# A change to a kernel

A Trainium2 kernel in Tile. Each change is traced through the code before it is run; then its result is given, and at the end why.

## The inputs

From the reference program:

~~~python
kernel_name = 'mk_seq_preln_d4_jaxref_r8_2dfd1f'
~~~

The reference program's inputs, by name, type and shape:

~~~text
L0_attn_x: float32 [4, 1024, 128]
L0_attn_Wq: float32 [128, 128]
L0_attn_Wk: float32 [128, 128]
L0_attn_Wv: float32 [128, 128]
L0_attn_Wb: float32 [128, 8]
L0_attn_ln_w: float32 [128]
L0_attn_ln_b: float32 [128]
L0_ffn_W1: float32 [128, 512]
L0_ffn_b1: float32 [512]
L0_ffn_quantum_phases: float32 [512]
L0_ffn_quantum_weights_real: float32 [512]
L0_ffn_quantum_weights_imag: float32 [512]
L0_ffn_W2: float32 [512, 128]
L0_ffn_b2: float32 [128]
L1_attn_W_Q: float32 [128, 128]
L1_attn_W_KV: float32 [128, 256]
L1_attn_W1: float32 [128, 128]
L1_attn_b1: float32 [128]
L1_attn_W2: float32 [128, 128]
L1_attn_b2: float32 [128]
L1_ffn_gate_w: float32 [128, 8]
L1_ffn_gate_b: float32 [8]
L1_ffn_expert_w: float32 [8, 128, 128]
L1_ffn_expert_b: float32 [8, 128]
L2_attn_Wq: float32 [128, 128]
L2_attn_bq: float32 [128]
L2_attn_Wk: float32 [128, 128]
L2_attn_bk: float32 [128]
L2_attn_Wv: float32 [128, 1024]
L2_attn_bv: float32 [1024]
L2_attn_gamma: float32 [128]
L2_attn_beta: float32 [128]
L2_ffn_W_r: float32 [128, 128]
L2_ffn_W_k: float32 [128, 128]
L2_ffn_W_v: float32 [128, 128]
L2_ffn_mu_r: float32 [128]
L2_ffn_mu_k: float32 [128]
L3_attn_q_w: float32 [128, 128]
L3_attn_k_w: float32 [128, 128]
L3_attn_v_w: float32 [128, 128]
L3_attn_out_w: float32 [128, 128]
L3_attn_out_b: float32 [128]
L3_ffn_w_gate: float32 [8, 128]
L3_ffn_w1: float32 [8, 128, 64]
L3_ffn_w2: float32 [8, 64, 128]
L3_ffn_w3: float32 [8, 128, 64]
L3_ffn_sw1: float32 [128, 128]
L3_ffn_sw2: float32 [128, 128]
L3_ffn_sw3: float32 [128, 128]
L3_ffn_expert_bias: float32 [8]
~~~

## The kernel

This version passes the check below. Parts that the changes do not touch are left out, as marked.

~~~python
import math
from contextlib import ExitStack
import concourse.bass as bass
import concourse.tile as tile
from concourse import mybir
from concourse._compat import with_exitstack
from concourse.masks import make_identity
F32 = mybir.dt.float32
AF = mybir.ActivationFunctionType
ALU = mybir.AluOpType
AX = mybir.AxisListType
PSUM = bass.MemoryType.PSUM
P = 128
NB, SEQ, D = 4, 1024, 128
TPB = SEQ // P
NT = NB * TPB
# ... lines 17 to 19 left out
STEP = 0.001 * 2.0 / (NB * D)
LAYERS = (0, 1, 2, 3, 4, 5, 6, 7)
class Net:
    def __init__(self, ctx, tc, w, out):
        self.tc, self.nc, self.w, self.out = tc, tc.nc, w, out
        nc = self.nc
        self.ctx = ctx
        self.const = ctx.enter_context(tc.tile_pool(name="const", bufs=1))
        self.x = self.const.tile([P, NT, D], F32, tag="x", name="x")
        self.xnT = self.const.tile([P, NB * SEQ], F32, tag="xnT", name="xnT")
        self.ident = self.const.tile([P, P], F32, tag="ident", name="ident")
        make_identity(nc, self.ident)
        self.ones = self.const.tile([P, P], F32, tag="ones", name="ones")
        nc.vector.memset(self.ones, 1.0)
        self.eps = self.const.tile([P, 1], F32, tag="eps", name="eps")
        nc.vector.memset(self.eps, EPS)
        xv = w["L0_attn_x"].rearrange("b (i p) d -> p (b i) d", p=P)
        for b in range(NB):
            nc.sync.dma_start(self.x[:, b * TPB : (b + 1) * TPB, :], xv[:, b * TPB : (b + 1) * TPB, :])
    def load(self, tag, src, shape):
        t = self.const.tile(shape, F32, tag=tag, name=tag)
        self.nc.sync.dma_start(t, src)
# ... lines 42 to 56 left out
    def stats(self, pool, src, n):
        nc = self.nc
        mv = pool.tile([P, n, 2], F32, tag="mv", name="mv")
        for i in range(n):
            st = pool.tile([P, 6], F32, tag="st", name="st", bufs=4)
            nc.vector.bn_stats(st, src[:, i, :])
            nc.vector.bn_aggr(mv[:, i, :], st)
        rs = pool.tile([P, n], F32, tag="rs", name="rs")
        nc.scalar.activation(rs, mv[:, :, 1], AF.Sqrt, bias=self.eps)
        nc.vector.reciprocal(rs, rs)
        return mv, rs
    def norm(self, pool, dst, src, mv, rs, i):
        self.nc.vector.tensor_scalar(dst, src, mv[:, i, 0:1], rs[:, i : i + 1], ALU.subtract, ALU.mult)
    def layernorm(self, twice=None, steps=None):
        nc, tc = self.nc, self.tc
        with tc.tile_pool(name="ln", bufs=2) as pool, tc.tile_pool(name="ln_ps", bufs=4, space=PSUM) as ps:
            for b in range(NB):
# ... lines 74 to 78 left out
                if twice is not None:
# ... lines 80 to 84 left out
                for q in range(TPB // 4):
                    tp = ps.tile([P, 4, P], F32, tag="tp", name="tp")
                    for i in range(4):
                        nc.tensor.transpose(tp[:, i, :], xn[:, 4 * q + i, :], self.ident)
                    dst = self.tok(b * TPB + 4 * q, 512)
                    src = tp.rearrange("p a b -> p (a b)")
                    if steps is not None:
                        n = 512 // steps
                        dst = self.xnT.rearrange("p (c b i) -> p c b i", b=NB, i=steps)[:, n * q : n * q + n, b, :]
                        src = src.rearrange("p (c i) -> p c i", i=steps)
                    if twice is not None:
                        nc.vector.tensor_scalar(dst, src, twice[0], twice[1], ALU.mult, ALU.add)
                    else:
                        nc.scalar.copy(dst, src)
# ... lines 99 to 107 left out
    def l0_attn(self):
        nc, tc = self.nc, self.tc
        wkvb, wq, ln_w, ln_b = self.l0
        H, HD, C = 8, 16, 32
        NS, LAG = SEQ // C, 11
        PARTS = (0, 7, 11, 14, 16, 18, 21, 25, 31)
        mm = nc.tensor.matmul
        tok = self.xnT.rearrange("p (c r) -> p c r", r=P)
        with ExitStack() as c_:
            one = c_.enter_context(tc.tile_pool(name="dn1", bufs=1))
            two = c_.enter_context(tc.tile_pool(name="dn2", bufs=2))
            dram = c_.enter_context(tc.tile_pool(name="dnd", bufs=1, space=bass.MemoryType.DRAM))
            ld = dram.tile([NS, NB, H, C, C], F32, tag="ld", name="ld")
            td = dram.tile([NS, NB, H, C, C], F32, tag="td", name="td")
# ... lines 122 to 142 left out
            nc.vector.tensor_copy(pick, self.ident.rearrange("p (j v) -> p j v", j=4)[:, :, 0:HD])
            for S in Ss:
                nc.vector.tensor_scalar_mul(
                    S.rearrange("p g b (j v) -> p (g b) j v", j=4),
                    self.ident.rearrange("p (j v) -> p j v", j=4)[:, :, HD:].unsqueeze(1).to_broadcast([P, 2 * NB, 4, HD]),
# ... lines 148 to 166 left out
            with tc.tile_pool(name="dnl", bufs=NB) as ln, tc.tile_pool(name="dnp", bufs=3, space=PSUM) as pp_, tc.tile_pool(
                name="dnx", bufs=2, space=PSUM
            ) as ps:
                st = [self.stats(ln, self.x[:, b * TPB : (b + 1) * TPB, :], TPB) for b in range(NB)]
                for i in range(TPB):
                    c4 = slice(4 * i, 4 * i + 4)
                    tp = ps.tile([P, NB, P], F32, tag="tp", name="tp")
                    for b in range(NB):
                        xn = ln.tile([P, D], F32, tag="xn", name="xn")
                        self.norm(ln, xn, self.x[:, b * TPB + i, :], *st[b], i)
                        nc.tensor.transpose(tp[:, b, :], xn, self.ident)
                    nc.scalar.copy(
                        tok[:, c4].rearrange("p c (b t) -> p b c t", b=NB), tp.rearrange("p b (c t) -> p b c t", c=4)
                    )
                    for c in (4 * i, 4 * i + 2):
                        c2 = slice(c, c + 2)
                        pp = pp_.tile([P, 2, 512], F32, tag="pp", name="pp")
                        for j in range(2):
                            mm(pp[:, j, 0:264], lhsT=tok[:, c + j], rhs=wkvb, start=True, stop=True)
                        sg = two.tile([P, 2, 136], F32, tag="sg", name="sg")
                        nc.scalar.activation(sg, pp[:, :, 128:264], AF.Sigmoid)
                        v = two.tile([P, 2, D], F32, tag="v", name="v")
                        nc.vector.tensor_mul(v, pp[:, :, 128:256], sg[:, :, 0:128])
                        nc.scalar.copy(vk[:, c2, :, 0:HD], pp[:, :, 0:128].rearrange("p c (h d) -> p c h d", h=H))
# ... lines 191 to 196 left out
                        sq = two.tile(sh, F32, tag="sq", name="sq")
                        nc.gpsimd.tensor_mul(sq, vk[:, c2, :, 0:HD], vk[:, c2, :, 0:HD])
                        nc.vector.tensor_reduce(rn[:, c2, :], sq, axis=AX.X, op=ALU.add)
# ... lines 200 to 203 left out
            ptp = c_.enter_context(tc.tile_pool(name="dnt", bufs=1, space=PSUM))
# ... lines 205 to 209 left out
            for g in range(2):
                mm(sp[:, g].rearrange("p a b -> p (a b)"), lhsT=z[:, 0:P], rhs=z, start=g == 0, stop=True, skip_group_check=True)
            kT, qs, Ls, Ts, late = {}, {}, {}, {}, {}
            def score(w, r):
                sc = psc.tile([P, 4, 512], F32, tag="sc", name="sc")
                for g in range(2):
                    for j in range(4):
                        hr = slice(32 * j, 32 * j + 32)
                        mm(sc[:, j, g * P : g * P + P], lhsT=w[hr, g, :], rhs=r[hr, g, :], start=True, stop=True)
                return sc[:, :, 0 : 2 * P].rearrange("p j (g t) -> p j g t", g=2)
            def flip(c):
# ... lines 221 to 223 left out
                tp = ptp.tile([P, 2, 2, P], F32, tag="tp", name="tp")
                for i, t in enumerate((kn, vk[:, c])):
                    for g in range(2):
                        nc.tensor.transpose(
                            tp[:, i, g, :], t[:, 4 * g : 4 * g + 4, :].rearrange("p a b -> p (a b)"), self.ident
                        )
                kt = two.tile([P, 2, P], F32, tag="kt", name="kt", bufs=LAG + 3)
                nc.scalar.copy(kt, tp[:, 0])
                bt = two.tile([P, 2, P], F32, tag="bt", name="bt", bufs=3)
                nc.scalar.copy(bt, tp[:, 1])
                kT[c] = (kt, bt)
            def gram(c):
                kt, bt = kT[c]
                sc = score(kt, bt)
                kk = two.tile([P, H, P], F32, tag="kk", name="kk")
                nc.scalar.copy(kk.rearrange("p (j g) t -> p j g t", g=2), sc)
                for b in range(NB):
                    r = slice(C * b, C * b + C)
                    nc.sync.dma_start(ld[c, b].rearrange("h s t -> s h t"), kk[r, :, r])
                if c % 4 == 3:
                    Ls[c // 4] = L = two.tile([P, C, C], F32, tag="L", name="L")
                    nc.sync.dma_start(L, ld[c - 3 : c + 1].rearrange("c b h s t -> (c b h) s t"))
            def solve(n, part):
# ... lines 247 to 258 left out
                if part == 7:
                    nc.sync.dma_start(td[4 * n : 4 * n + 4].rearrange("c b h s t -> (c b h) s t"), T)
            def fetch(c):
                tb = tbs[c % len(tbs)]
                for b in range(NB):
                    r = slice(C * b, C * b + C)
                    nc.sync.dma_start(tb[r, :, r], td[c, b].rearrange("h s t -> s h t"))
            def query(n):
                qs[n] = qp = two.tile([P, 4, 2, P], F32, tag="qp", name="qp")
                pq = psc.tile([P, 4, 512], F32, tag="sc", name="pq")
                for g in range(2):
                    mm(
# ... lines 271 to 273 left out
                    nc.scalar.copy(qp[:, :, g, :], pq[:, g, :].rearrange("p (c t) -> p c t", c=4))
            def apply(c):
                tb = tbs[c % len(tbs)]
                wp = psm.tile([P, 2, P], F32, tag="sm", name="wp")
                for g in range(2):
                    for j in range(4):
                        mm(
# ... lines 281 to 284 left out
                nc.scalar.copy(wu, wp)
                return wu
            def with_state(out, w, g):
                for b in range(NB):
                    r = slice(C * b, C * b + C)
                    mm(out[r, g, :], lhsT=w[:, g, r], rhs=Ss[c % 2][:, g, b, :], start=True, stop=True)
            def attend(c):
                sc = score(kT[c][0], qs[c // 4][:, c % 4])
# ... lines 293 to 297 left out
                del kT[c]
                return mt
            def norm(n):
                o = two.tile([P, NB, D], F32, tag="on", name="on")
# ... lines 302 to 311 left out
            for slot in range(-LAG - 1, NS + 6):
# ... lines 313 to 315 left out
                if 0 <= c < NS:
                    mt = late.pop(c)
                    up = psm.tile([P, 2, 64], F32, tag="sm", name="up")
                    for g in range(2):
                        with_state(up, wus.pop(c) if g else wus[c], g)
# ... lines 321 to 338 left out
                if 0 <= c < NS:
                    oT = psm.tile([P, 2, P], F32, tag="sm", name="oT")
                    for g in range(2):
                        for j in range(4):
                            mm(
# ... lines 344 to 347 left out
                    nc.scalar.copy(ot, oT)
                    for g in range(2):
                        mm(
# ... lines 351 to 354 left out
                    if c + 1 < NS:
                        for j in range(4):
                            r, d = slice(32 * j, 32 * j + HD), slice(HD * j, HD * j + HD)
                            nc.scalar.copy(Ss[(c + 1) % 2][r, :, :, d], sp[r, :, :, d])
                    op = psm.tile([P, 2, 64], F32, tag="sm", name="op")
                    for g in range(2):
                        with_state(op, qs[c // 4][:, c % 4], g)
                        mm(
# ... lines 363 to 366 left out
                    nc.scalar.copy(o, op.rearrange("p g d -> p (g d)"))
# ... lines 368 to 372 left out
                if 0 <= c + LAG < NS:
                    gram(c + LAG)
# ... lines 375 to 378 left out
    def l0_ffn_load(self):
        W2 = self.w["L0_ffn_W2"]
        self.f0 = dict(
            W1=self.mat("L0_ffn_W1"),
            W2=self.load("L0_ffn_W2", W2.rearrange("(c p) d -> p c d", p=P), [P, 4, D]),
# ... lines 384 to 387 left out
    def turns(self, pool, r, shape):
        nc = self.nc
        n = pool.tile(shape, F32, tag="rnd", name="rnd")
        nc.vector.tensor_scalar(n, r, MAGIC, MAGIC, ALU.add, ALU.subtract)
        nc.vector.tensor_sub(r, r, n)
    def l0_ffn(self):
# ... lines 394 to 398 left out
        with tc.tile_pool(name="f0", bufs=2) as two, tc.tile_pool(name="f0c", bufs=1) as one, tc.tile_pool(
            name="f0h", bufs=4, space=PSUM
        ) as ph, tc.tile_pool(name="f0o", bufs=2, space=PSUM) as po:
            ang = one.tile([P, 3, NF], F32, tag="ang", name="ang")
            nc.vector.tensor_scalar_mul(ang[:, 1, :], f["th"], INV)
            nc.vector.tensor_scalar(ang[:, 2, :], f["th"], INV, 0.25, ALU.mult, ALU.add)
            nc.vector.scalar_tensor_tensor(ang[:, 0, :], f["b1"], 0.1, f["th"], ALU.mult, ALU.add)
            nc.vector.tensor_scalar_mul(ang[:, 0, :], ang[:, 0, :], INV)
            self.turns(one, ang, [P, 3, NF])
            sc = one.tile([P, 2, NF], F32, tag="sc", name="sc")
            nc.scalar.activation(sc, ang[:, 1:3, :], AF.Sin, scale=TWO_PI)
            co = one.tile([P, NF], F32, tag="co", name="co")
            nc.vector.tensor_mul(co, sc[:, 1, :], f["wr"])
            nc.vector.tensor_mul(sc[:, 0, :], sc[:, 0, :], f["wi"])
            nc.vector.tensor_add(co, co, sc[:, 0, :])
            nc.vector.scalar_tensor_tensor(co, co, 0.1, f["wi"], ALU.mult, ALU.mult)
            for n in range(NB * SEQ // 512):
                act = two.tile([P, NF, 512], F32, tag="act", name="act")
                for c in range(NF):
                    hp = ph.tile([P, 512], F32, tag="hp", name="hp")
                    nc.tensor.matmul(
                        hp, lhsT=f["W1"][:, c * P : (c + 1) * P], rhs=self.tok(4 * n, 512), start=True, stop=True
                    )
                    r = two.tile([P, 512], F32, tag="r", name="r")
                    nc.vector.tensor_scalar(r, hp, 0.1 * INV, ang[:, 0, c : c + 1], ALU.mult, ALU.add)
                    self.turns(two, r, [P, 512])
                    s = two.tile([P, 512], F32, tag="s", name="s")
                    nc.scalar.activation(s, r, AF.Sin, scale=TWO_PI)
                    nc.vector.scalar_tensor_tensor(s, s, co[:, c : c + 1], hp, ALU.mult, ALU.add)
                    nc.scalar.activation(act[:, c, :], s, AF.Relu, bias=f["b1"][:, c : c + 1])
                for i in range(4):
                    op = po.tile([P, D], F32, tag="op", name="op")
                    for c in range(NF):
                        nc.tensor.matmul(
                            op, lhsT=act[:, c, i * P : (i + 1) * P], rhs=f["W2"][:, c, :], start=c == 0, stop=False
                        )
                    nc.tensor.matmul(op, lhsT=self.ones[0:1, :], rhs=f["b2"], start=False, stop=True)
                    self.add_x(4 * n + i, op)
    def l1_attn_load(self):
        wb1 = self.const.tile([P, 129], F32, tag="wb1", name="wb1")
        wb2 = self.const.tile([P, 257], F32, tag="wb2", name="wb2")
        self.l1_weights(wb1, wb2)
        self.l1 = (wb1, wb2, self.mat("L1_attn_W_KV"), self.mat("L1_attn_W_Q"))
    def l1_weights(self, wb1, wb2):
        nc = self.nc
        nc.sync.dma_start(wb1[:, 0:128], self.w["L1_attn_W1"])
        nc.sync.dma_start(wb1[:, 128:129], self.w["L1_attn_b1"].unsqueeze(1))
        nc.sync.dma_start(wb2[:, 0:128], self.w["L1_attn_W2"])
        nc.sync.dma_start(wb2[:, 128:256], self.w["L1_attn_W2T"])
        nc.sync.dma_start(wb2[:, 256:257], self.w["L1_attn_b2"].unsqueeze(1))
    def l1_attn(self):
        nc, tc = self.nc, self.tc
        wb1, wb2, wkv, wq = self.l1
        W1, B1 = wb1[:, 0:128], wb1[:, 128:129]
        W2, B2 = wb2[:, 0:128], wb2[:, 256:257]
        self.layernorm()
        with ExitStack() as c_:
            one = c_.enter_context(tc.tile_pool(name="l1c", bufs=1))
            two = c_.enter_context(tc.tile_pool(name="l1", bufs=2))
            kT = one.tile([P, SEQ, NB], F32, tag="kT", name="kT")
            vT = one.tile([P, SEQ, NB], F32, tag="vT", name="vT")
            with tc.tile_pool(name="l1p", bufs=4, space=PSUM) as ps:
                for n in range(NB * SEQ // 512):
                    b, s = n // 2, (n % 2) * 512
                    for dst, cols in ((kT, slice(0, 128)), (vT, slice(128, 256))):
                        pp = ps.tile([P, 512], F32, tag="pp", name="pp")
                        nc.tensor.matmul(pp, lhsT=wkv[:, cols], rhs=self.tok(4 * n, 512), start=True, stop=True)
                        if dst is kT:
                            nc.vector.tensor_copy(dst[:, s : s + 512, b], pp)
                        else:
                            nc.scalar.copy(dst[:, s : s + 512, b], pp)
            bad = self.l1_rounds(one, kT, vT)
            many = nc.values_load(bad[0:1, 0:1], min_val=0, max_val=1)
            with tc.If(many > 0):
                self.l1_steps(kT, vT)
        with tc.tile_pool(name="l1o", bufs=2) as two, tc.tile_pool(name="l1q", bufs=2, space=PSUM) as ps:
            b2p = ps.tile([1, D], F32, tag="b2p", name="b2p", bufs=1)
            nc.tensor.transpose(b2p, B2, self.ident)
            b2r = two.tile([1, D], F32, tag="b2r", name="b2r", bufs=1)
            nc.scalar.copy(b2r, b2p)
            for n in range(NB * SEQ // 512):
                qp = ps.tile([P, 512], F32, tag="qp", name="qp")
                nc.tensor.matmul(qp, lhsT=wq, rhs=self.tok(4 * n, 512), start=True, stop=True)
                q = two.tile([P, 512], F32, tag="q", name="q")
# ... lines 483 to 492 stand in the diff
                    nc.tensor.matmul(op, lhsT=self.ones[0:1, :], rhs=b2r, start=False, stop=True)
                    self.add_x(4 * n + i, op)
    def l1_rounds(self, keep, kT, vT):
        nc, tc = self.nc, self.tc
# ... lines 497 to 503 stand in the diff
        with ExitStack() as c_:
            one = c_.enter_context(tc.tile_pool(name="rdc", bufs=1))
            two = c_.enter_context(tc.tile_pool(name="rd", bufs=2))
            php = c_.enter_context(tc.tile_pool(name="rdh", bufs=2, space=PSUM))
            pyp = c_.enter_context(tc.tile_pool(name="rdy", bufs=1, space=PSUM))
            ptr = c_.enter_context(tc.tile_pool(name="rdt", bufs=2, space=PSUM))
            pgr = c_.enter_context(tc.tile_pool(name="rdg", bufs=2, space=PSUM))
            mask = one.tile([P, P], F32, tag="mask", name="mask")
            nc.gpsimd.memset(mask, -STEP)
            nc.gpsimd.affine_select(
# ... lines 514 to 539 stand in the diff
                for dst, src in ((moved, d), (size, new)):
# ... lines 541 to 631 stand in the diff
            cp = ptr.tile([1, 1], F32, tag="tr", name="cp")
            mm(cp, lhsT=kept, rhs=self.ones[:, 0:1], start=True, stop=True)
            nc.vector.tensor_scalar(bad, cp, float(2 * NC * P) - 0.5, None, ALU.is_lt)
        return bad
    def l1_steps(self, kT, vT):
        nc, tc = self.nc, self.tc
        wb1, wb2 = self.l1[:2]
        CH = 16
        self.l1_weights(wb1, wb2)
        with tc.tile_pool(name="stc", bufs=1) as one, tc.tile_pool(name="st", bufs=2) as two, tc.tile_pool(
            name="sts", bufs=1, space=PSUM
        ) as ps:
            with tc.For_i(0, SEQ, CH) as i:
                kc = one.tile([P, CH, NB], F32, tag="kc", name="kc")
                nc.vector.tensor_copy(kc, kT[:, bass.ds(i, CH), :])
                vc = one.tile([P, CH, NB], F32, tag="vc", name="vc")
                nc.vector.tensor_copy(vc, vT[:, bass.ds(i, CH), :])
                for j in range(CH):
                    self.l1_step(ps, two, kc[:, j, :], vc[:, j, :])
    def l1_step(self, ps, sb, k, v):
        nc = self.nc
        wb1, wb2 = self.l1[:2]
        W1, B1 = wb1[:, 0:128], wb1[:, 128:129]
        W2, W2T, B2, W2TB = wb2[:, 0:128], wb2[:, 128:256], wb2[:, 256:257], wb2[:, 128:257]
        def t4(tag):
            return sb.tile([P, NB], F32, tag=tag, name=tag)
        def step(w, u):
            nc.vector.scalar_tensor_tensor(w, u, -STEP, w, ALU.mult, ALU.add)
        hp = ps.tile([P, NB], F32, tag="hp", name="hp")
        nc.tensor.matmul(hp, lhsT=W1, rhs=k, start=True, stop=True)
        s = t4("s")
        nc.scalar.activation(s, hp, AF.Sigmoid, bias=B1)
        a = t4("a")
        nc.vector.scalar_tensor_tensor(a, hp, B1, s, ALU.add, ALU.mult)
        yp = ps.tile([P, NB], F32, tag="yp", name="yp")
        nc.tensor.matmul(yp, lhsT=W2, rhs=a, start=True, stop=True)
        g = t4("g")
        nc.vector.scalar_tensor_tensor(g, s, -1.0, a, ALU.add, ALU.mult)
        nc.vector.tensor_sub(g, s, g)
        dy = t4("dy")
        nc.vector.scalar_tensor_tensor(dy, yp, B2, v, ALU.add, ALU.subtract)
        rp = ps.tile([NB, 4, P], F32, tag="rp", name="rp")
        rows = sb.tile([NB, 4, 129], F32, tag="rows", name="rows")
        nc.vector.memset(rows, 1.0)
        for i, t in enumerate((a, g, dy, k)):
            nc.tensor.transpose(rp[:, i, :], t, self.ident)
        nc.scalar.copy(rows[:, :, 0:P], rp)
        ar, gr, dr, kr = (rows[:, i, 0:P] for i in range(4))
        dp = ps.tile([NB, P], F32, tag="dp", name="dp")
        nc.tensor.matmul(dp, lhsT=dy, rhs=W2T, start=True, stop=True)
        dh = sb.tile([NB, P], F32, tag="dh", name="dh")
        nc.vector.tensor_mul(dh, dp, gr)
        u1 = ps.tile([P, P], F32, tag="u1", name="u1")
        nc.tensor.matmul(u1, lhsT=kr, rhs=dh, start=True, stop=True)
        step(W1, u1)
        ub = ps.tile([P, 1], F32, tag="ub", name="ub")
        nc.tensor.matmul(ub, lhsT=dh, rhs=self.ones[0:NB, 0:1], start=True, stop=True)
        step(B1, ub)
        u2 = ps.tile([P, P], F32, tag="u2", name="u2")
        nc.tensor.matmul(u2, lhsT=ar, rhs=dr, start=True, stop=True)
        step(W2, u2)
        u3 = ps.tile([P, 129], F32, tag="u3", name="u3")
        nc.tensor.matmul(u3, lhsT=dr, rhs=rows[:, 0, :], start=True, stop=True)
        step(W2TB, u3)
    def l1_ffn_load(self):
        ew = self.w["L1_ffn_expert_w"]
        self.f1 = (
            self.mat("L1_ffn_gate_w"), self.spread("L1_ffn_gate_b"),
            self.load("L1_ffn_expert_w", ew.rearrange("e d f -> d e f"), [D, 8, D]),
            self.mat("L1_ffn_expert_b"),
        )
    def gates(self, pool, psum, w, bias):
        nc, E = self.nc, 8
        gp = psum.tile([P, NT, E], F32, tag="gp", name="gp", bufs=1)
        for t in range(NT):
            nc.tensor.matmul(gp[:, t, :], lhsT=self.tok(t), rhs=w, start=True, stop=True)
        g = pool.tile([P, NT, E], F32, tag="g", name="g")
        if bias is None:
            nc.vector.tensor_copy(g, gp)
        else:
            nc.vector.tensor_add(g, gp, bias.unsqueeze(1).to_broadcast([P, NT, E]))
        r = pool.tile([P, NT], F32, tag="gr", name="gr")
# ... lines 714 to 717 left out
        nc.vector.tensor_reduce(r, g, axis=AX.X, op=ALU.add)
# ... lines 719 to 721 left out
    def l1_ffn(self):
        nc, tc = self.nc, self.tc
        gw, gb, ew, eb = self.f1
        E = 8
        self.layernorm()
        with tc.tile_pool(name="f1c", bufs=1) as one, tc.tile_pool(name="f1", bufs=3) as two, tc.tile_pool(
            name="f1p", bufs=2, space=PSUM
        ) as ps:
# ... lines 730 to 734 left out
            nc.vector.tensor_reduce(sm, g, axis=AX.X, op=ALU.add)
# ... lines 736 to 740 left out
            for t in range(NT):
                tp = ps.tile([E, P], F32, tag="tp", name="tp", bufs=1)
                nc.tensor.transpose(tp, g[:, t, :], self.ident)
                gT = two.tile([E, P], F32, tag="gT", name="gT")
                nc.scalar.copy(gT, tp)
# ... lines 746 to 748 left out
                for h in range(2):
                    ep = ps.tile([P, 4, D], F32, tag="ep", name="ep")
                    nc.tensor.matmul(
                        ep.rearrange("p a b -> p (a b)"), lhsT=self.tok(t),
                        rhs=ew[:, 4 * h : 4 * h + 4, :].rearrange("p a b -> p (a b)"), start=True, stop=True,
                    )
                    for j in range(4):
                        e = 4 * h + j
                        nc.vector.scalar_tensor_tensor(
                            self.x[:, t, :], ep[:, j, :], g[:, t, e : e + 1], self.x[:, t, :], ALU.mult, ALU.add
                        )
    def padded(self, pool, tag, src, H, HD):
# ... lines 761 to 763 left out
        nc.gpsimd.tensor_copy(t[:, :, 0:HD], src.rearrange("p (h d) -> p h d", h=H))
        return t
    def attention(self, H, HD, scale, weights, prepare, finish, last=False):
        nc, tc = self.nc, self.tc
        G = H // 4
# ... lines 769 to 773 left out
        with ExitStack() as c:
            one = c.enter_context(tc.tile_pool(name="at1", bufs=1))
            two = c.enter_context(tc.tile_pool(name="at2", bufs=2))
            dram = c.enter_context(tc.tile_pool(name="atd", bufs=1, space=bass.MemoryType.DRAM))
            pap = c.enter_context(tc.tile_pool(name="ata", bufs=2, space=PSUM))
            sm = c.enter_context(tc.tile_pool(name="ats", bufs=3, space=PSUM))
            pop = c.enter_context(tc.tile_pool(name="ato", bufs=1, space=PSUM))
            qcol, kcol, vrow = prepare(one, sm)
            md = dram.tile([M, 2, 4, 4, P], F32, tag="md", name="md")
            ones = one.tile([1, 4, 32], F32, tag="ones1", name="ones1")
            nc.gpsimd.memset(ones, 0.0)
            nc.gpsimd.memset(ones[:, :, HD : HD + 1], 1.0)
            cp = sm.tile([P, 1], F32, tag="sm", name="cp")
            nc.tensor.matmul(
                cp, lhsT=ones.rearrange("p a b -> p (a b)"), rhs=self.ones[0:1, 0:1], start=True, stop=True
# ... lines 789 to 800 left out
            for t in vring:
                nc.gpsimd.memset(t, 0.0)
                lp, lt = (slice(64, P), slice(TPB - 1, TPB)) if last else (slice(0, P), slice(0, TPB))
                nc.gpsimd.memset(t[lp, lt, :, HD : HD + 1], 1.0)
# ... lines 805 to 810 left out
            batch = [dict() for _ in range(NB)]
# ... lines 812 to 814 left out
            def value(b):
# ... lines 816 to 821 left out
                if vrow is None:
                    nc.scalar.copy(
# ... lines 824 to 831 left out
            def project(b, w_, name, col):
# ... lines 833 to 839 left out
                if col is None:
                    nc.scalar.copy(t, pp)
                else:
                    nc.scalar.activation(t, pp, AF.Identity, bias=col)
            def spread(m, name):
                t, src = state[m][name], batch[m // G][name]
                for j in range(4):
                    h = 4 * (m % G) + j
                    nc.sync.dma_start(t[32 * j : 32 * j + HD, :], src[h * HD : h * HD + HD, :])
# ... lines 849 to 852 left out
            def negate(m, h):
# ... lines 854 to 860 left out
                if last:
# ... lines 862 to 868 left out
                    nc.scalar.activation(cr, cr, AF.Exp, scale=scale)
# ... lines 870 to 880 left out
            def scan(m, turn, hp):
# ... lines 882 to 892 left out
                def reduce():
                    out = st["bm"][i // 4][:, i % 4, 2 * hp : 2 * hp + 2, :]
# ... lines 895 to 901 left out
            def weigh(m, turn, j):
# ... lines 903 to 913 left out
                nc.scalar.activation(es[turn][:, j, :], pb, AF.Exp, scale=scale)
            def gather(m, turn, half):
# ... lines 916 to 918 left out
                if kc == 0:
                    if half == 0:
                        return
                    st["po"] = pop.tile([P, 512], F32, tag="po", name="po")
# ... lines 923 to 925 left out
                cols = slice(0, 512) if kc == 0 else slice(256 * half, 256 * half + 256)
# ... lines 927 to 932 left out
                if half == 1:
# ... lines 934 to 936 left out
            jobs = {}
            def at(turn, rnd, what, *args):
                jobs.setdefault((turn, rnd), []).append((what, args))
# ... lines 940 to 971 left out
            while t < (M + 1) * TURNS or jobs:
                scans, weighs = t < M * TURNS, TURNS <= t < (M + 1) * TURNS
                for rnd in range(2):
# ... lines 975 to 985 left out
                    w, half = (t - 2, 1) if rnd == 0 else (t - 1, 0)
                    if TURNS <= w < (M + 1) * TURNS:
                        gather(w // TURNS - 1, w % TURNS, half)
                    for what, args in jobs.pop((t, rnd), ()):
# ... lines 990 to 997 left out
    def l2_attn(self):
        nc, a = self.nc, self.a2
        H, HD = 8, 16
        self.layernorm(twice=(a["gamma"], a["beta"]))
        with self.tc.tile_pool(name="a2", bufs=1) as one:
            wv = one.tile([P, P], F32, tag="wvs", name="wvs")
            nc.vector.tensor_reduce(wv, a["wv"].rearrange("p (d j) -> p d j", j=8), axis=AX.X, op=ALU.add)
            def prepare(pool, psum):
                row = pool.tile([1, P], F32, tag="row", name="row")
                nc.vector.tensor_reduce(row, a["bv"].rearrange("p (d j) -> p d j", j=8), axis=AX.X, op=ALU.add)
                vp = psum.tile([P, P], F32, tag="sm", name="vp")
                nc.tensor.matmul(vp, lhsT=self.ones[0:1, :], rhs=row, start=True, stop=True)
# ... lines 1010 to 1012 left out
            def finish(b, o, sums, corr, pool, pair):
                rec = pool.tile([P, 8, H], F32, tag="rec", name="rec")
                def weights():
                    tp = pair("tp").rearrange("p (r h) -> p r h", r=8)
                    sv = sums.rearrange("p (s r) -> p r s", r=8)
                    for r in range(8):
                        nc.tensor.transpose(tp[:, r, 0:H], sv[:, r, :], self.ident[0:H, 0:H])
                    nc.vector.reciprocal(rec, tp[:, :, 0:H])
                def turn():
                    tp = pair("tp2").rearrange("p (r h d) -> p r h d", r=8, h=H)
                    ov = o.rearrange("p (s r) -> p r s", r=8)
                    for r in range(8):
                        nc.tensor.transpose(tp[:, r, :, :].rearrange("p h d -> p (h d)"), ov[:, r, :], self.ident)
                    ob = pool.tile([P, H, 8, HD], F32, tag="ob", name="ob")
                    nc.vector.tensor_mul(
                        ob.rearrange("p h r d -> p r h d"), tp, rec.unsqueeze(3).to_broadcast([P, 8, H, HD])
# ... lines 1029 to 1038 left out
    def l2_ffn(self):
# ... lines 1040 to 1042 left out
        with tc.tile_pool(name="f2c", bufs=1) as one, tc.tile_pool(name="f2", bufs=2) as two, tc.tile_pool(
            name="f2p", bufs=2, space=PSUM
        ) as ps:
            mi = one.tile([P, 2], F32, tag="mi", name="mi")
            nc.vector.tensor_scalar(mi[:, 0:1], mr, -1.0, 1.0, ALU.mult, ALU.add)
            nc.vector.tensor_scalar(mi[:, 1:2], mk, -1.0, 1.0, ALU.mult, ALU.add)
            for b in range(NB):
                xb = self.tok(b * TPB, SEQ)
                mixed = []
                for i, mu in ((0, mr), (1, mk)):
                    m = two.tile([P, SEQ], F32, tag=f"m{i}", name=f"m{i}")
                    nc.gpsimd.memset(m[:, 0:1], 0.0)
                    nc.scalar.activation(m[:, 1:SEQ], xb[:, 0 : SEQ - 1], AF.Copy, scale=mi[:, i : i + 1])
                    nc.vector.scalar_tensor_tensor(m, xb, mu, m, ALU.mult, ALU.add)
                    mixed.append(m)
                for n in range(SEQ // 512):
# ... lines 1059 to 1077 left out
                    nc.scalar.activation(r, rp, AF.Sigmoid)
# ... lines 1079 to 1086 left out
    def l3_attn(self):
        nc, a = self.nc, self.a3
        H, HD = 16, 8
# ... lines 1090 to 1092 left out
        def finish(b, o, sums, corr, pool, pair):
# ... lines 1094 to 1096 left out
            def weights():
                tp = pair("tp").rearrange("p (i h) -> p i h", i=TPB)
                for i in range(TPB):
                    nc.tensor.transpose(tp[:, i, 0:H], sums[:, i * P : i * P + P], self.ident[0:H, 0:H])
                nc.vector.scalar_tensor_tensor(rec, corr, 1.0, tp[:, :, 0:H], ALU.add, ALU.mult)
# ... lines 1102 to 1104 left out
            def turn():
                tp = pair("tp2").rearrange("p (i d) -> p i d", i=TPB)
                for i in range(TPB):
                    nc.tensor.transpose(tp[:, i, :], o[:, i * P : i * P + P], self.ident)
                nc.vector.tensor_mul(
                    att.rearrange("p i (h d) -> p i h d", h=H), tp.rearrange("p i (h d) -> p i h d", h=H),
                    rec.unsqueeze(3).to_broadcast([P, TPB, H, HD]),
                )
            def back():
                tp = pair("tp3").rearrange("p (i d) -> p i d", i=TPB)
                for i in range(TPB):
                    nc.tensor.transpose(tp[:, i, :], att[:, i, :], self.ident)
                nc.scalar.copy(oo, tp)
# ... lines 1118 to 1126 left out
    def l3_ffn_load(self):
# ... lines 1128 to 1131 left out
        self.f3 = dict(
# ... lines 1133 to 1135 left out
            bias=self.spread("L3_ffn_expert_bias"),
        )
    def ranks(self, pool, s, n):
# ... lines 1139 to 1155 left out
        nc.vector.tensor_reduce(rank, gt, axis=AX.X, op=ALU.add)
        return rank
    def l3_ffn(self):
        nc, tc, f = self.nc, self.tc, self.f3
        E, HID = 8, 64
        self.layernorm()
        with ExitStack() as c:
            one = c.enter_context(tc.tile_pool(name="f3c", bufs=1))
            two = c.enter_context(tc.tile_pool(name="f3", bufs=2))
            ps = c.enter_context(tc.tile_pool(name="f3p", bufs=2, space=PSUM))
            for n in range(NB * SEQ // 512):
                gp = ps.tile([P, 512], F32, tag="pa", name="gp_")
                nc.tensor.matmul(gp, lhsT=f["s1"], rhs=self.tok(4 * n, 512), start=True, stop=True)
# ... lines 1169 to 1171 left out
                nc.scalar.activation(s, gp, AF.Sigmoid)
                nc.vector.tensor_mul(s, gp, s)
# ... lines 1174 to 1183 left out
            nc.vector.tensor_add(s, score, f["bias"].unsqueeze(1).to_broadcast([P, NT, E]))
# ... lines 1185 to 1190 left out
            nc.vector.tensor_scalar(off, keep, 1.0, BIG, ALU.subtract, ALU.mult)
# ... lines 1192 to 1197 left out
            for j in range(2):
# ... lines 1199 to 1201 left out
                nc.vector.tensor_reduce(wt[:, :, j], tmp, axis=AX.X, op=ALU.add)
            part = one.tile([P, E], F32, tag="part", name="part")
            nc.vector.tensor_reduce(part, hot.rearrange("p t j e -> p e (t j)"), axis=AX.X, op=ALU.add)
            cp = ps.tile([P, E], F32, tag="pd", name="cp", bufs=1)
            nc.tensor.matmul(cp, lhsT=self.ones, rhs=part, start=True, stop=True)
# ... lines 1207 to 1210 left out
            rows = one.tile([P, NT, 2], F32, tag="ri", name="rows")
            nc.gpsimd.iota(
                rows, pattern=[[2 * P, NT], [1, 2]], base=0, channel_multiplier=2, allow_small_or_imprecise_dtypes=True
# ... lines 1214 to 1216 left out
            nc.vector.tensor_tensor(
                past[:, :, 1:], rows.rearrange("p t j -> p (t j)").unsqueeze(2).to_broadcast([P, NT * 2, E]),
# ... lines 1219 to 1241 left out
            for q in range(NT * 2 // 4):
                zp = ps.tile([E * E, 4, P], F32, tag="pa", name="zp")
                for i in range(4):
                    nc.tensor.transpose(
                        zp[:, i, :], z[:, 4 * q + i, :, :].rearrange("p a b -> p (a b)"), self.ident
                    )
                zT = two.tile([E * E, 4, P], F32, tag="zT", name="zT")
                nc.scalar.copy(zT, zp)
# ... lines 1250 to 1260 left out
                nc.scalar.activation(sg, ri[:, :, 0:HID], AF.Sigmoid)
# ... lines 1262 to 1271 left out
            tp = ps.tile([HID, E * E], F32, tag="pd", name="tp", bufs=1)
            nc.tensor.transpose(tp, hs, self.ident[0 : E * E, 0 : E * E])
            hT = one.tile([HID, E * E], F32, tag="hT", name="hT")
            nc.vector.tensor_copy(hT, tp)
# ... lines 1276 to 1281 left out
    def run(self):
# ... lines 1283 to 1287 left out
        for i in LAYERS:
            getattr(self, names[i])()
            if i == 0:
                self.const = self.ctx.enter_context(tc.tile_pool(name="const2", bufs=1))
# ... lines 1292 to 1326 left out
~~~

## The check

Each version is built for the chip and then run in the instruction-level simulator with its race detector on. The run must end, and the outputs must be finite and agree with the reference within bounds. A version can fail by a data race, a semaphore race, a deadlock, NaN or inf, wrong values, a read of memory that it has not written, or a refusal by the build. The simulator fills memory that was never written with NaN and refuses most reads of bytes that still belong to an earlier tile. Tile gives a tile its slot at its first write; tiles of one tag take their slots in the order in which the code first writes them, while other ready work may be reordered; a deadlock over slots is found when the kernel is built.

## Change 1, to the kernel above

~~~diff
--- before.py
+++ after.py
@@ -483,10 +483,8 @@
                 nc.scalar.copy(q, qp)
                 hp = ps.tile([P, 512], F32, tag="hp", name="hp")
                 nc.tensor.matmul(hp, lhsT=W1, rhs=q, start=True, stop=True)
-                s = two.tile([P, 512], F32, tag="s", name="s")
-                nc.scalar.activation(s, hp, AF.Sigmoid, bias=B1)
                 a = two.tile([P, 512], F32, tag="a", name="a")
-                nc.vector.scalar_tensor_tensor(a, hp, B1, s, ALU.add, ALU.mult)
+                nc.scalar.activation(a, hp, AF.Silu, bias=B1)
                 for i in range(4):
                     op = ps.tile([P, D], F32, tag="op", name="op")
                     nc.tensor.matmul(op, lhsT=a[:, i * P : (i + 1) * P], rhs=W2, start=True, stop=False)
@@ -497,7 +495,7 @@
         wb1, wb2 = self.l1[:2]
         W1, B1 = wb1[:, 0:128], wb1[:, 128:129]
         W2, W2T, B2, W2TB = wb2[:, 0:128], wb2[:, 128:256], wb2[:, 256:257], wb2[:, 128:257]
-        CH, ROUNDS = P // NB, 5
+        CH, ROUNDS = P // NB, 4
         NC = SEQ // CH
         mm = nc.tensor.matmul
         bad = keep.tile([1, 1], mybir.dt.int32, tag="bad", name="bad")
@@ -514,26 +512,17 @@
                 out=mask, in_=mask, compare_op=ALU.is_ge, fill=0.0, base=-1,
                 pattern=[[NB, CH], [0, NB]], channel_multiplier=-1,
             )
-            rowa = [one.tile([P, 129], F32, tag=f"ra{i}", name=f"ra{i}") for i in range(2)]
+            half = one.tile([P, 1], F32, tag="half", name="half")
+            nc.vector.memset(half, 0.5)
+            b1h = one.tile([P, 1], F32, tag="b1h", name="b1h")
+            nc.vector.tensor_scalar_mul(b1h, B1, 0.5)
+            rowa = [one.tile([P, 129], F32, tag=f"ra{i}", name=f"ra{i}") for i in range(4)]
             for r in rowa:
                 nc.gpsimd.memset(r, 1.0)
             moved = one.tile([P, 2 * NC], F32, tag="moved", name="moved")
             size = one.tile([P, 2 * NC], F32, tag="size", name="size")
             def sq(pool, tag, bufs=None):
                 return pool.tile([P, P], F32, tag=tag, name=tag, bufs=bufs)
-            def rows(c, src):
-                return src[:, c * CH : (c + 1) * CH, :].rearrange("p a b -> p (a b)")
-            def gram(c):
-                k = rows(c, kT)
-                gp = sq(pgr, "gr")
-                mm(gp, lhsT=k, rhs=k, start=True, stop=True)
-                gam = sq(two, "gam")
-                nc.vector.scalar_tensor_tensor(gam, gp, 1.0, mask, ALU.add, ALU.mult)
-                tp = sq(ptr, "tr")
-                nc.tensor.transpose(tp, k, self.ident)
-                kr = sq(two, "kr")
-                nc.scalar.copy(kr, tp)
-                return gam, kr
             def measure(i, new, old):
                 d = sq(two, "df")
                 nc.gpsimd.tensor_sub(d, new, old)
@@ -541,91 +530,147 @@
                     nc.vector.tensor_reduce(
                         dst[:, i : i + 1], src, axis=AX.X, op=ALU.add, apply_absolute_value=True
                     )
+            class Chunk:
+                def __init__(self, c):
+                    self.c = c
+                    self.k, self.v = (t[:, c * CH : (c + 1) * CH, :].rearrange("p a b -> p (a b)") for t in (kT, vT))
+                    self.ra = rowa[2 * (c % 2) : 2 * (c % 2) + 2]
+                    self.dh = self.dy = self.ar = self.hp = None
+                    self.n = 0
+                def gram(self):
+                    gp = sq(pgr, "gr")
+                    mm(gp, lhsT=self.k, rhs=self.k, start=True, stop=True)
+                    self.gam = sq(two, "gam")
+                    nc.vector.scalar_tensor_tensor(self.gam, gp, 1.0, mask, ALU.add, ALU.mult)
+                def k_rows(self):
+                    tp = sq(ptr, "tr")
+                    nc.tensor.transpose(tp, self.k, self.ident)
+                    self.kr = sq(two, "kr")
+                    nc.scalar.copy(self.kr, tp)
+                ident = self.ident
+                def h_corr(self, first):
+                    if first:
+                        self.hp = sq(php, "hp")
+                    mm(self.hp, lhsT=self.dh, rhs=self.gam, start=first, stop=not first)
+                def h_main(self, start, stop):
+                    if start:
+                        self.hp = sq(php, "hp")
+                    mm(self.hp, lhsT=W1, rhs=self.k, start=start, stop=stop)
+                def act(self):
+                    self.a = sq(two, "a", 4)
+                    nc.scalar.activation(self.a, self.hp, AF.Silu, bias=B1)
+                    self.t = sq(two, "t", 4)
+                    nc.scalar.activation(self.t, self.hp, AF.Tanh, bias=b1h, scale=0.5)
+                def dy_gram(self):
+                    ep = sq(pgr, "gr")
+                    mm(ep, lhsT=self.dy, rhs=self.dy, start=True, stop=True)
+                    self.dlt = sq(two, "dlt")
+                    nc.vector.tensor_mul(self.dlt, ep, mask)
+                def y_corr(self):
+                    self.yp = sq(pyp, "yp")
+                    mm(self.yp, lhsT=self.dr, rhs=self.lam, start=True, stop=False)
+                def y_main(self, start=False):
+                    if start:
+                        self.yp = sq(pyp, "yp")
+                    mm(self.yp, lhsT=W2, rhs=self.a, start=start, stop=True)
+                    self.last_dy, self.dy = self.dy, sq(two, "dy", 6)
+                    nc.vector.scalar_tensor_tensor(self.dy, self.yp, B2, self.v, ALU.add, ALU.subtract)
+                def a_rows(self):
+                    ta = sq(ptr, "tr")
+                    nc.tensor.transpose(ta, self.a, self.ident)
+                    self.w = sq(two, "w", 4)
+                    nc.scalar.activation(self.w, ta, AF.Identity, bias=half, scale=-0.5)
+                    self.last_ar, self.ar = self.ar, self.ra[self.n % 2]
+                    nc.scalar.copy(self.ar[:, 0:P], ta)
+                def t_rows(self):
+                    tt = sq(ptr, "tr")
+                    nc.tensor.transpose(tt, self.t, self.ident)
+                    self.m = sq(two, "m", 4)
+                    nc.vector.scalar_tensor_tensor(self.m, tt, -1.0, self.w, ALU.add, ALU.mult)
+                def a_gram(self):
+                    lp = sq(pgr, "gr")
+                    mm(lp, lhsT=self.a, rhs=self.a, start=True, stop=True)
+                    self.lam = sq(two, "lam", 4)
+                    nc.vector.scalar_tensor_tensor(self.lam, lp, 1.0, mask, ALU.add, ALU.mult)
+                def dp_corr(self):
+                    self.dp = sq(pyp, "dp")
+                    mm(self.dp, lhsT=self.dlt, rhs=self.last_ar[:, 0:P], start=True, stop=False)
+                def dp_main(self, start=False):
+                    if start:
+                        self.dp = sq(pyp, "dp")
+                    mm(self.dp, lhsT=self.dy, rhs=W2T, start=start, stop=True)
+                    self.last_dh, self.dh = self.dh, sq(two, "dh", 6)
+                    nc.vector.scalar_tensor_tensor(self.dh, self.m, 1.0, self.dp, ALU.add, ALU.mult)
+                    self.n += 1
+                def dy_rows(self):
+                    td = sq(ptr, "tr")
+                    nc.tensor.transpose(td, self.dy, self.ident)
+                    self.dr = sq(two, "dr", 4)
+                    nc.scalar.copy(self.dr, td)
+            def guess(q):
+                return [
+                    q.gram, lambda: (q.h_main(True, True), q.act()), q.k_rows, lambda: q.y_main(True), q.a_rows,
+                    q.t_rows, q.a_gram, lambda: q.dp_main(True), q.dy_rows,
+                ]
+            def update(w, u, by=-STEP):
+                nc.vector.scalar_tensor_tensor(w, u, by, w, ALU.mult, ALU.add)
             c_.enter_context(tc.manual_schedule())
-            gam, kr = gram(0)
-            hp = sq(php, "hp")
-            mm(hp, lhsT=W1, rhs=rows(0, kT), start=True, stop=True)
+            q = Chunk(0)
+            for job in guess(q):
+                job()
+            q.h_corr(True)
+            q.h_main(False, True)
             checks = []
             for c in range(NC):
-                k, v = rows(c, kT), rows(c, vT)
-                lam = dlt = ar = dr = dh = dy = ahead = None
-                for n in range(ROUNDS):
+                ahead = Chunk(c + 1) if c + 1 < NC else None
+                jobs = guess(ahead) if ahead else []
+                def some(k):
+                    for _ in range(min(k, len(jobs))):
+                        jobs.pop(0)()
+                for n in range(1, ROUNDS):
                     end = n == ROUNDS - 1
-                    s = sq(two, "s")
-                    nc.scalar.activation(s, hp, AF.Sigmoid, bias=B1)
-                    a = sq(two, "a")
-                    nc.vector.scalar_tensor_tensor(a, hp, B1, s, ALU.add, ALU.mult)
-                    p = sq(two, "p")
-                    nc.vector.scalar_tensor_tensor(p, s, -1.0, a, ALU.add, ALU.mult)
-                    g = sq(two, "g")
-                    nc.gpsimd.tensor_sub(g, s, p)
-                    if n > 0:
-                        ep = sq(pgr, "gr")
-                        mm(ep, lhsT=dy, rhs=dy, start=True, stop=True)
-                        dlt = sq(two, "dlt")
-                        nc.vector.tensor_mul(dlt, ep, mask)
+                    q.act()
+                    q.y_corr()
+                    q.dy_gram()
+                    some(2 if n > 1 else 1)
+                    q.y_main()
+                    q.a_rows()
+                    q.t_rows()
+                    q.dp_corr()
                     if not end:
-                        hn = sq(php, "hp")
-                        mm(hn, lhsT=W1, rhs=k, start=True, stop=False)
-                    yp = sq(pyp, "yp")
-                    if n > 0:
-                        mm(yp, lhsT=dr, rhs=lam, start=True, stop=False)
-                    mm(yp, lhsT=W2, rhs=a, start=n == 0, stop=True)
-                    last_dy, dy = dy, sq(two, "dy", 4)
-                    nc.vector.scalar_tensor_tensor(dy, yp, B2, v, ALU.add, ALU.subtract)
-                    last_ar, ar = ar, rowa[n % 2]
-                    tg = sq(ptr, "tr")
-                    nc.tensor.transpose(tg, g, self.ident)
-                    dp = sq(pyp, "dp")
-                    if n > 0:
-                        mm(dp, lhsT=dlt, rhs=last_ar[:, 0:P], start=True, stop=False)
-                    mm(dp, lhsT=dy, rhs=W2T, start=n == 0, stop=True)
-                    gr = sq(two, "gr")
-                    nc.scalar.copy(gr, tg)
-                    ta = sq(ptr, "tr")
-                    nc.tensor.transpose(ta, a, self.ident)
-                    nc.scalar.copy(ar[:, 0:P], ta)
-                    last_dh, dh = dh, sq(two, "dh", 4)
-                    nc.vector.tensor_mul(dh, dp, gr)
-                    td = sq(ptr, "tr")
-                    nc.tensor.transpose(td, dy, self.ident)
-                    dr = sq(two, "dr")
-                    nc.scalar.copy(dr, td)
+                        q.a_gram()
+                    q.dp_main()
+                    q.dy_rows()
                     if not end:
-                        lp = sq(pgr, "gr")
-                        mm(lp, lhsT=a, rhs=a, start=True, stop=True)
-                        mm(hn, lhsT=dh, rhs=gam, start=False, stop=True)
-                        lam = sq(two, "lam")
-                        nc.vector.scalar_tensor_tensor(lam, lp, 1.0, mask, ALU.add, ALU.mult)
-                        hp = hn
+                        hn = q.h_main(True, False)
+                    some(1 if not end else 9)
+                    if not end:
+                        q.h_corr(False)
                     if n == 1:
                         for args in checks:
                             measure(*args)
-                    if n == 2 and c + 1 < NC:
-                        ahead = gram(c + 1)
-                def update(w, u):
-                    nc.vector.scalar_tensor_tensor(w, u, -STEP, w, ALU.mult, ALU.add)
                 u1 = sq(pgr, "gr")
-                mm(u1, lhsT=kr, rhs=dh, start=True, stop=True)
+                mm(u1, lhsT=q.kr, rhs=q.dh, start=True, stop=True)
                 update(W1, u1)
                 ub = ptr.tile([P, 1], F32, tag="tr", name="ub")
-                mm(ub, lhsT=dh, rhs=self.ones[:, 0:1], start=True, stop=True)
+                mm(ub, lhsT=q.dh, rhs=self.ones[:, 0:1], start=True, stop=True)
                 update(B1, ub)
-                if c + 1 < NC:
-                    hp = sq(php, "hp")
-                    mm(hp, lhsT=W1, rhs=rows(c + 1, kT), start=True, stop=True)
+                update(b1h, ub, -0.5 * STEP)
+                if ahead:
+                    ahead.h_corr(True)
                 u2 = sq(pgr, "gr")
-                mm(u2, lhsT=ar[:, 0:P], rhs=dr, start=True, stop=True)
+                mm(u2, lhsT=q.ar[:, 0:P], rhs=q.dr, start=True, stop=True)
                 update(W2, u2)
+                if ahead:
+                    ahead.h_main(False, True)
                 u3 = ptr.tile([P, 129], F32, tag="tr", name="u3")
-                mm(u3, lhsT=dr, rhs=ar, start=True, stop=True)
+                mm(u3, lhsT=q.dr, rhs=q.ar, start=True, stop=True)
                 update(W2TB, u3)
-                checks = [(2 * c, dh, last_dh), (2 * c + 1, dy, last_dy)]
-                if ahead is not None:
-                    gam, kr = ahead
+                checks = [(2 * c, q.dh, q.last_dh), (2 * c + 1, q.dy, q.last_dy)]
+                q = ahead
             for args in checks:
                 measure(*args)
-            nc.vector.scalar_tensor_tensor(moved, size, 2.0 ** -20, moved, ALU.mult, ALU.subtract)
+            nc.vector.scalar_tensor_tensor(moved, size, 2.0 ** -18, moved, ALU.mult, ALU.subtract)
             nc.vector.tensor_scalar(moved, moved, 0.0, None, ALU.is_ge)
             kept = one.tile([P, 1], F32, tag="kept", name="kept")
             nc.vector.tensor_reduce(kept, moved, axis=AX.X, op=ALU.add)
~~~

### Trace

1. Hunks in the diff's order.
   - `l1_attn` tail: the Sigmoid and multiply become one `AF.Silu` into `a`; tag `s` goes.
   - `l1_rounds` header: `ROUNDS` goes from 5 to 4.
   - Setup: `half` and `b1h` ([P,1]) are added, `rowa` grows from 2 to 4 tiles, and the old `rows`/`gram` go.
   - Round loop: rewritten as class `Chunk` plus a job list for the next chunk, interleaved by `some(k)`. PSUM tags are `hp` (`rdh`, 2), `yp` and `dp` (`rdy`, 1 each), `tr` (`rdt`, 2) and `gr` (`rdg`, 2). SBUF rings `a`, `t`, `w`, `m`, `dr`, `lam` are 4 deep; `dy`, `dh` are 6 deep.
   - Threshold: 2^-20 becomes 2^-18.

2. First hunk. `nc.scalar.activation(a, hp, AF.Silu, bias=B1)` reads PSUM and a [P,1] SBUF bias and writes SBUF, which is legal for ScalarE. Silu(h+b) equals (h+b)·sigmoid(h+b), the removed expression. The Trainium skill's page "ScalarE: Activation LUTs" lists Silu among the functions and says a compiler pass places the table loads. Nothing here fails.

3. Setup names. `half` is memset to 0.5 before the first `a_rows`; `b1h` is `B1 * 0.5` before the first `act`. In the class body, `ident = self.ident` takes the enclosing method's `self`, so the `self.ident` inside `Chunk` methods resolves to the class attribute. All four `rowa` tiles are memset to 1.0, so column 128 is written before `u3` reads it.

4. Derivative algebra. `w = 0.5 - 0.5a`; `m = (t - 1)·w`; `dh = (m + 1)·dp`. With s = (1+t)/2, m+1 = 1 + (t-1)(1-a)/2 = s + a(1-s), the Silu derivative. `t` is tanh of 0.5·hp + 0.5·B1, which is right. `update(b1h, ub, -0.5 * STEP)` keeps b1h at half of B1. Closed.

5. Fewer rounds could leave the fixed point less converged. The check on `moved` sets `bad`, and `tc.If(many > 0)` runs `l1_steps`, which reloads the weights. Whether the looser threshold admits too much error cannot be settled numerically here, but no certain value fault follows.

6. PSUM capacity. Each [P,P] F32 tile takes one bank: hp 2, yp 1, dp 1, tr 2, gr 2, which is 8 of 8. `sq(pool, tag, bufs=None)` passes no count for `yp` and `dp`, so `bufs=1` of pool `rdy` applies to each tag.

7. The `hp` ring by hand. Chunk 0: H0 (guess, slot 0), H1 (`h_corr(True)`, slot 1). At c=0, n=1: `act` reads H1; `h_main(True, False)` opens H2 in slot 0; `some(1)` runs the next chunk's `h_main(True, True)` as H3 in slot 1, free since `act` has read H1; `h_corr(False)` closes H2. At n=2, H4 takes a free slot after `act` has read H2. At the chunk end, H5 takes a free slot, and H3 has been read by the next chunk's `act`. Two open groups never share a bank, so `start=True` clears no other group's bits. Closed.

8. The job list by hand at c=0. Nine jobs: 0 gram, 1 h_main+act, 2 k_rows, 3 y_main(True), 4 a_rows, 5 t_rows, 6 a_gram, 7 dp_main(True), 8 dy_rows. At n=1, `some(2 if n > 1 else 1)` pops job 0, and the later `some(1 if not end else 9)` pops job 1. At n=2 the first `some` pops jobs 2 and 3, and the later one job 4. At n=3, jobs 5 and 6, then 7 and 8. Nothing is left over.

9. Does job 3 meet an open `yp`? At n=2 the order is `q.act()`, `q.y_corr()`, `q.dy_gram()`, `some(2)`, `q.y_main()`. `y_corr` does `self.yp = sq(pyp, "yp")` and writes it with `start=True, stop=False`. That takes the only `yp` slot. Its remaining accessors are `mm(self.yp, lhsT=W2, rhs=self.a, ...)` and the `dy` read, both in `q.y_main()`, after `some(2)`. Job 3 is `ahead.y_main(True)`, which creates another `yp` tile and writes it first. Its write waits for the release of q's tile.

10. Could the order bend? A tile's release depends on all its accessors, so q's slot is freed only after q's W2 matmul and its `dy` read. Those are issued after the ahead matmul on TensorE, and this code lies under `c_.enter_context(tc.manual_schedule())`, which by its name keeps the written order. The ahead matmul waits for q's release, while q's closing matmul stands behind it. That is a cycle. The printed code asks for a manual order.

11. Same question for `dp`. `q.dp_corr()` and `q.dp_main()` have only `q.a_gram()` between them, with no `some`. Job 7 runs after `q.dp_main()` at n=3, so q's `dp` is already read. At n=1 only job 0 falls in the `yp` window, and at n=3 jobs 5 and 6, which use `tr` and `gr`. Only job 3 collides, for every c from 0 to NC-2; at the last chunk `jobs` is empty.

12. Other rings. `dy` order is q1, ahead0, q2, q3, ahead1, then the measure of q2 and q3, within 6. `dh` order is q1, q2, q3, ahead0, ahead1, then the measure of q2 and q3, within 6. `kr` and `gam` hold two chunks in 2 slots. `rowa` uses two tiles per chunk parity, and q's last rows are read by `u3` before the chunk of the same parity starts guessing. `a`, `t`, `w` and `lam` hold one value of each chunk at a time. No second cycle appears.

13. Weighing. The algebra, names and other rings hold. The single `yp` slot is held by an open accumulation at c=0, n=2 when the next chunk's `y_main(True)` asks for it, ahead of the matmul that would close and release it. The forecast is a deadlock over the slot, found when the kernel is built; the remaining doubt is how strictly the manual schedule keeps the written order.

Verdict before the run: it deadlocks (chance of passing: 9 in 100).

### Result

The version deadlocked.

~~~text
DeadlockException: Deadlock detected!
Tile yp_6044 (needed by I-6045, InstMatmult from kernel.py::575) is waiting for a slot of tag 'yp' (without tag= or offset=, a tile's tag is its name) of pool 'rdy' (bufs=1); all of that tag's slots are held by yp_6034.
If the tiles on a line above must be live at the same time, raise bufs= for their tag or give some of them another tag.
  line 1368, in kernel: with tile.TileContext(nc) as tc:
~~~

## Trying a fix

Steps 9 and 10 found it: `yp_6034` is the open tile of `q.y_corr()`, `yp_6044` that of job 3, and I-6045 its first matmul, with `bufs=1` in `rdy`. With PSUM full, job 3 must run before `q.y_corr()` opens its tile.

~~~diff
--- before.py
+++ after.py
@@ -631,7 +631,7 @@
                     end = n == ROUNDS - 1
                     q.act()
-                    q.y_corr()
                     q.dy_gram()
                     some(2 if n > 1 else 1)
+                    q.y_corr()
                     q.y_main()
                     q.a_rows()
~~~

Job 3 now writes, closes and reads its `yp` before `q.y_corr()` asks for the slot, and no job falls between the two matmuls of q's group. At n=3 job 6 takes a `lam` before `q.y_corr()` reads q's, within the ring of 4; `dr` gets no new tile there. No bank is added. What remains is numerical: `Silu`, the tanh form, fewer rounds and the looser threshold have not yet been run. Chance of passing: 85 in 100.

The patched version passed the check.

The run confirms that the deadlock is gone and that the outputs, `Silu`, 4 rounds and 2^-18 included, pass together; no hunk was tested alone, and the patched version was not run on a chip. The patch cures the fault. It gives up issuing the correction matmul before `q.dy_gram()` and the jobs, at n=1 and n=3 too. "job 3 must run before" is too strong: `some(...)` placed after `q.y_main()` would also keep job 3 out of the open group.

## Why change 1 failed

The rule is that a tile's slot is released only after all the tile's accessors, so under a fixed order on TensorE no job may first write, with a TensorE instruction, a tile of a one-slot tag between the opening and the closing matmul of another tile of that tag. It comes from the message together with the code's order. In the kernel before the change nothing used `yp` between its two matmuls; within the rounds only `gram(c + 1)` ran ahead, after `yp` was read.

On a chip. The build stops while the instructions are being ordered, so no program exists and nothing reaches a chip.

The trace in hindsight. Steps 9 and 10 decided it, and both hold. Step 10 took the fixed order from a name, "by its name keeps the written order". The patched version also bears on step 5's doubt: with 4 rounds and 2^-18 it met the check, though the result does not show whether `tc.If(many > 0)` took the fallback.

To carry over. When a software pipeline slips another chunk's jobs between the opening and closing matmul of an accumulation under a manual schedule, list the tags those jobs first write and compare each with the slots still held open there.
